# A change to a kernel

A Trainium2 kernel in raw Bass. Each change is traced through the code before it is run; then its result is given, and at the end why.

## The inputs

The reference program's inputs, by name, type and shape:

~~~text
L0_attn_x: float32 [4, 1024, 512]
L0_attn_conv_w: float32 [512, 1, 4]
L0_attn_conv_b: float32 [512]
L0_attn_xproj_w: float32 [160, 512]
L0_attn_dtproj_w: float32 [512, 128]
L0_attn_dtproj_b: float32 [512]
L0_attn_A_log: float32 [512, 16]
L0_attn_D_skip: float32 [512]
L0_ffn_Wg1: float32 [8, 512]
L0_ffn_Wg2: float32 [8, 8]
L0_ffn_Wup: float32 [8, 256, 512]
L0_ffn_bup: float32 [8, 256]
L0_ffn_Wdown: float32 [8, 512, 256]
L0_ffn_bdown: float32 [8, 512]
L0_c: float32 [4, 512]
L0_wmod: float32 [512, 3072]
~~~

## The kernel

This version passes the check below. Parts that the changes do not touch are left out, as marked.

~~~python
import concourse.bass as bass
from concourse import mybir
from contextlib import ExitStack
T, D, NS, NC = 4096, 512, 16, 8
CT, FT = 512, 256
NE, NM = 8, 16
AHEAD, A_END, LAG, DEFER = 2, 0.98, 3, 10
VAR = 0
Q1, Q2, QS = 0, 0, 0
WA, WB, WC = 0.9, 1.1, 1.4
EARLY, GAP, LOAD = 16, 3, 3
def adaln_kernel(nc, x, pvec, alog, ct, wmod, xpT, dtT, wg1T, wg2T, wupT, bup, wdT, bdn, out):
    f32, f32r, u32 = mybir.dt.float32, mybir.dt.float32r, mybir.dt.uint32
    ALU, ACT = mybir.AluOpType, mybir.ActivationFunctionType
    EPS = 1e-5
    ctx = ExitStack()
    with ctx:
        def sb(name, shape, dt=f32):
            return ctx.enter_context(nc.sbuf_tensor(name, shape, dt))
        ACC = sb("ACC", [128, 10, D])
        U = sb("U", [128, 4, CT])
        DELP = sb("DELP", [128, 2, 4, CT + 3])
        DEL = DELP[:, :, :, 3:CT + 3]
        DU = sb("DU", [128, 2, 4, CT])
        BR = sb("BR", [128, 2, CT])
        DB = sb("DB", [128, 3, CT])
        H = sb("H", [128, 2, 4, CT])
        G = sb("G", [128, 4, FT])
        TY = sb("TY", [128, 4 * FT])
        XH = sb("XH", [128, 4 * FT])
        TG = sb("TG", [NE, FT])
        TO = sb("TO", [128, D])
        TH = TY[:, 0:2 * FT].rearrange("p (s t) -> p s t", s=2)
        YS = TY[:, 2 * FT:4 * FT].rearrange("p (s t) -> p s t", s=2)
        SR = sb("SR", [128, 2, FT])
        H2H = sb("H2H", [128, 4, FT], f32r)
        H2L = sb("H2L", [128, 4, FT], f32r)
        WUH = sb("WUH", [128, 4, 2048], f32r)
        WUL = sb("WUL", [128, 4, 2048], f32r)
        WD = sb("WD", [128, NM, D])
        GB = sb("GB", [128, D])
        DAS = sb("DAS", [128, CT])
        XP = sb("XP", [128, 4, 160])
        DTP = sb("DTP", [128, D])
        PV = sb("PV", [128, 4, 7])
        BUP = sb("BUP", [128, NM])
        BUPH = sb("BUPH", [128, NM])
        AN = sb("AN", [128, 4, NS])
        CTX = sb("CTX", [128, 4, 4])
        SC = sb("SC", [128, 4, 4])
        MOD = sb("MOD", [128, 5, 4, 4])
        MT1 = sb("MT1", [128, 16])
        MT2 = sb("MT2", [128, 16])
        DGA = sb("DGA", [128, 4, 4])
        WG1 = sb("WG1", [128, 4, NE])
        WG2 = sb("WG2", [NE, NE])
        BDN = sb("BDN", [NE, D])
        ID = sb("ID", [128, 128])
        ONE = sb("ONE", [128, 1])
        MH = sb("MH", [128, 4])
        IO = sb("IO", [128, NE])
        CTM = sb("CTM", [128, 2, 4, NS])
        ST = sb("ST", [128, NS, 4])
        HC = sb("HC", [128, 4, 3])
        NA = [sb(f"NA{i}", [128, 4, k]) for i, k in enumerate((6, 2, 1, 1))]
        NF = [sb(f"NF{i}", [128, 2, k]) for i, k in enumerate((6, 2, 1, 1))]
        LG = sb("LG", [128, 2, NE])
        MX = sb("MX", [128, 2, NE])
        IX = sb("IX", [128, 2, NE], u32)
        IXF = sb("IXF", [128, 2, NE])
        DM = sb("DM", [128, 2])
        PE1 = sb("PE1", [128, 2])
        P1 = sb("P1", [128, 2])
        P2 = sb("P2", [128, 2])
        S1 = sb("S1", [128, 2, NE])
        S2 = sb("S2", [128, 2, NE])
        STT = sb("STT", [NE, 2, FT])
        banks = [ctx.enter_context(nc.psum_tensor(f"pb{i}", [128, 512], f32)) for i in range(8)]
        nb = 2 if VAR == 0 else 1
        DA = [b[:] for b in banks[0:nb]] + [DAS[:]]
        rings = {"h": banks[2:4] if VAR != 1 else banks[1:4], "u": banks[4:6] if VAR != 2 else [banks[1], banks[4], banks[5]]}
        DN = banks[6:8]
        ND = len(DA)
        bscr = nc.dram_tensor("bscr", [NC, NS, CT], f32).ap()
        sscr = nc.dram_tensor("sscr", [2 * NC, NE, FT], f32).ap()
        gscr = nc.dram_tensor("gscr", [4, D], f32).ap()
        sems = {e: ctx.enter_context(nc.semaphore(f"s_{e}")) for e in ("pe", "act", "dve", "pool")}
        queue = {e: [] for e in ("pe", "act", "dve", "pool", "sp")}
        count = {}
        tick = {}
        def after(e, names):
            for name in names:
                s, v = tick[name]
                queue[e].append(lambda eng, s=s, v=v: eng.wait_ge(s, v))
        def op(e, name, fn, *names):
            after(e, names)
            count[e] = count.get(e, 0) + 1
            tick[name] = (sems[e], count[e])
            queue[e].append(lambda eng: fn(eng).then_inc(sems[e], 1))
        def dma(sem, name, dst, src, *names):
            after("sp", names)
            if sem not in sems:
                sems[sem] = ctx.enter_context(nc.semaphore(f"s_{sem}"))
            count[sem] = count.get(sem, 0) + 16
            tick[name] = (sems[sem], count[sem])
            queue["sp"].append(lambda eng: eng.dma_start(dst, src).then_inc(sems[sem], 16))
        held = {r: [None] * len(rings[r]) for r in rings}
        turn = {r: len(rings[r]) - 1 for r in rings}
        def take(ring="u"):
            n = len(rings[ring])
            i = next(k % n for k in range(turn[ring] + 1, turn[ring] + n + 1) if held[ring][k % n] != "open")
            turn[ring] = i
            last = held[ring][i]
            held[ring][i] = "open"
            return (ring, i), rings[ring][i], () if last is None else last
        def give(i, *names):
            held[i[0]][i[1]] = names
        def mm(bank, name, pairs, *names, each=()):
            after("pe", names)
            n = len(pairs)
            for k, (l, r) in enumerate(pairs):
                after("pe", each[k:k + 1])
                if k < n - 1:
                    queue["pe"].append(lambda eng, l=l, r=r, k=k: eng.matmul(bank, l, r, start=k == 0, stop=False))
                else:
                    op("pe", name, lambda eng: eng.matmul(bank, l, r, start=n == 1, stop=True))
        def tp(dst, src, name, *names):
            k = src.shape[0]
            op("pe", name, lambda eng: eng.transpose(dst, src, ID[0:k, 0:k]), *names)
# ... lines 130 to 135 left out
                                          allow_small_or_imprecise_dtypes=True))
        x_v = x.rearrange("(c j p) d -> c p j d", p=128, j=4)
        wm_v = wmod.rearrange("(k p) (g n) -> g p k n", p=128, g=6)
        WDv = WD[:].rearrange("p (g k) d -> p g k d", g=4)
        where = [WDv[:, 0], WDv[:, 1], WDv[:, 2], WDv[:, 3], DEL[:, 1], DU[:, 1]]
        dma("c", "ctx", CTX[:], ct)
        dma("x", ("x", 0), DU[:, 0], x_v[0])
        dma("c2", "pv", PV[:], pvec)
        dma("wm1", ("wm", 1), where[1], wm_v[1])
        dma("wm0", ("wm", 0), where[0], wm_v[0])
        dma("c3", "alog", AN[:], alog)
        dma("c4", "xp", XP[:], xpT.rearrange("(k p) e -> p k e", p=128))
        dma("c5", "dtp", DTP[:], dtT)
        dma("wm2", ("wm", 2), where[2], wm_v[2])
        dma("wm4", ("wm", 4), where[4], wm_v[4])
        dma("wm5", ("wm", 5), where[5], wm_v[5])
        dma("wm3", ("wm", 3), where[3], wm_v[3])
        dma("xa0", ("xa", 0, 0), ACC[:, 0:2], x_v[0][:, 0:2])
        dma("xa1", ("xa", 0, 1), ACC[:, 4:6], x_v[0][:, 2:4])
        dma("c6", "wg1", WG1[:], wg1T.rearrange("(k p) e -> p k e", p=128))
# ... lines 156 to 161 left out
        op("dve", "sc", lambda e: e.tensor_scalar(SC[:], SC[:], 0.5, None, ALU.mult), "sc1")
        def clamp(src, dst, tmp, name, *names):
            op("dve", name + "a", lambda e: e.tensor_scalar(tmp, src, 0.0, 2.0, ALU.is_ge, ALU.mult), *names)
            op("dve", name + "b", lambda e: e.tensor_scalar(tmp, tmp, -1.0, None, ALU.add), name + "a")
            op("dve", name + "c", lambda e: e.tensor_tensor(dst, src, tmp, ALU.mult), name + "b")
            op("dve", name, lambda e: e.scalar_tensor_tensor(out=dst, in0=dst, scalar=0.25, in1=tmp, op0=ALU.max,
                                                             op1=ALU.mult), name + "c")
        def modulation(g, row, *names):
            box = {}
            def rows():
                i, bank, free = take()
                box["i"] = (i, bank)
                mm(bank[0:4, :], ("modp", g), [(SC[:, k, :], where[g][:, k, :]) for k in range(4)],
                   ("wm", g), "sc", *free)
            def copy():
                i, bank = box["i"]
                op("act", ("modr", g), lambda e: e.activation(row, bank[0:4, :], ACT.Copy), ("modp", g), *names)
                give(i, ("modr", g))
            def cols():
                i, bank, free = take()
                box["i"] = (i, bank)
                for dt in range(4):
                    tp(bank[:, dt * 4:dt * 4 + 4], row[:, dt * 128:dt * 128 + 128], ("modt", g, dt), ("modr", g), *free)
                    free = ()
            def store():
                i, bank = box["i"]
                dst = MOD[:, g].rearrange("p d b -> p (d b)")
                if g in (1, 4):
                    op("dve", ("mod", g), lambda e: e.tensor_scalar(dst, bank[:, 0:16], 1.0, None, ALU.add),
                       ("modt", g, 3))
                elif g == 2:
                    op("dve", "ga0", lambda e: e.tensor_copy(MT1[:], bank[:, 0:16]), ("modt", g, 3))
                    clamp(MT1[:], dst, MT2[:], "ga", "ga0")
                    op("dve", "dga", lambda e: e.tensor_tensor(
                        DGA[:], MOD[:, 2], PV[:, :, 6:7].to_broadcast([128, 4, 4]), ALU.mult), "ga", "pv")
                else:
                    op("dve", ("mod", g), lambda e: e.tensor_copy(dst, bank[:, 0:16]), ("modt", g, 3))
                give(i, "ga0" if g == 2 else ("mod", g))
            return [rows, copy, cols, store]
        GR0, GR1 = ACC[0:4, 8], ACC[0:4, 9]
        def gb_rows():
            i, bank, free = take()
            mm(bank[0:4, :], "gbp", [(SC[:, k, :], where[5][:, k, :]) for k in range(4)], ("wm", 5), "sc", *free)
            op("act", "gb0", lambda e: e.activation(GR0, bank[0:4, :], ACT.Copy), "gbp")
            give(i, "gb0")
        def gb_clamp():
            clamp(GR0, GR0, GR1, "gb", "gb0")
            dma("gs", "gs", gscr, GR0, "gb")
        def decay():
            op("act", "an0", lambda e: e.activation(AN[:], AN[:], ACT.Exp), "alog")
            op("dve", "an", lambda e: e.tensor_scalar(AN[:], AN[:], -1.0, None, ALU.mult), "an0")
        def late():
            op("dve", "buph", lambda e: e.tensor_scalar(BUPH[:], BUP[:], 0.5, None, ALU.mult), "bup")
        def gbload(b):
            w = () if b == 0 else (("to", 4 * b - 1, 1),)
            dma("gbl", ("gb", b), GB[:], gscr[b:b + 1, :].to_broadcast([128, D]), "gs", *w)
        def SA(g, dt, c):
            return MOD[:, g, dt, c // 2:c // 2 + 1]
        def PVc(dt, k):
            return PV[:, dt, k:k + 1]
        def weights():
            wu_v = wupT.rearrange("(k p) (h n) -> k h p n", p=128, h=2)
            def piece(i):
                k, h = divmod(i, 2)
                src, sl = (XH, TY)[h][:], slice(h * 1024, h * 1024 + 1024)
                dma(f"wu{h}", ("wu", i), src, wu_v[k, h], *((("wlo", i - 2),) if i > 1 else ()))
                op("act", ("whi", i), lambda e: e.activation(WUH[:, k, sl], src, ACT.Copy), ("wu", i))
                op("dve", ("wlo", i), lambda e: e.tensor_tensor(WUL[:, k, sl], src, WUH[:, k, sl].bitcast(f32),
                                                                ALU.subtract), ("whi", i), ("wu", i))
            def down_weights(g):
                dma(f"wd{g}", ("wd", g), WDv[:, g], wdT.rearrange("(g k p) o -> g p k o", p=128, k=4)[g], ("modp", g))
                if g == 0:
                    gbload(0)
            th = []
            for i in range(8):
                th.append((4, lambda i=i: piece(i)))
                if i < 4:
                    th.append((.1, lambda i=i: down_weights(i)))
            return th
        def tile_of(c, j):
            return ACC[:, 2 * (c % 2) + j] if j < 2 else ACC[:, 4 + 2 * (c % 3) + j - 2]
        def norm_stats(key, tiles, free, BS, MV, RS, NMR):
            n = len(tiles)
            def one(j):
                ap, w = tiles[j]
                op("dve", (key, "bs", j), lambda e: e.bn_stats(BS[:, j], ap), w, *free)
                op("dve", (key, "mv", j), lambda e: e.bn_aggr(MV[:, j], BS[:, j]), (key, "bs", j))
            def second():
                op("pool", (key, "r0"), lambda e: e.tensor_scalar(RS[:, 0:n, 0], MV[:, 0:n, 1], EPS, None, ALU.add),
                   (key, "mv", n - 1))
                op("pool", (key, "rs"), lambda e: e.tensor_tensor(RS[:, 0:n, 0], RS[:, 0:n, 0], MH[:, 0:n], ALU.pow),
                   (key, "r0"))
                op("pool", (key, "n0"), lambda e: e.tensor_tensor(NMR[:, 0:n, 0], MV[:, 0:n, 0], RS[:, 0:n, 0], ALU.mult),
                   (key, "rs"))
                op("pool", (key, "nm"), lambda e: e.tensor_scalar(NMR[:, 0:n, 0], NMR[:, 0:n, 0], -1.0, 1.0, ALU.mult,
                                                                  ALU.mult), (key, "n0"))
            return [lambda j=j: one(j) for j in range(n)] + [second]
        def load_x(c):
            dma("x", ("x", c), DU[:, c % 2], x_v[c],
                *(("gbp",) if c == 1 else (("dbu", c - 2, NS - 1, 3),)))
        def part_a(c):
            th = []
            a = c % 2
            HM, XN = DELP[:, a], DU[:, a]
            DTT, BCT = XN[:, 3], XN[0:32, 2]
            old = () if c < 2 else (("da", c - 2, NS - 1, 3), ("dbu", c - 2, NS - 1, 3))
            if c == 1:
                old = (("modp", 4),)
            if c > 1:
# ... lines 271 to 275 left out
            def xn(j):
                op("act", ("A", c, "xn", j), lambda e: e.activation(XN[:, j], XN[:, j], ACT.Identity,
                                                                    scale=NA[2][:, j], bias=NA[3][:, j]),
                   (("A", c), "nm"))
            for j in range(4):
                th.append((.7, lambda j=j: xn(j)))
            def pad():
                if c % 2:
                    op("pool", ("pad", c), lambda e: e.tensor_copy(HM[:, :, 0:3], HC[:]), ("hc", c - 1), *old)
                else:
                    op("pool", ("pad", c), lambda e: e.memset(HM[:, :, 0:3], 0.0), *old)
# ... lines 287 to 294 left out
            def ev(dt):
# ... lines 296 to 301 left out
                    op("pool", ("hc", c), lambda e: e.tensor_copy(HC[:], HM[:, :, 512:515]), ("A", c, "hm", 3),
                       *((("pad", c - 1),) if c > 1 else ()))
                w = (("flip", c - 1, -1, 3, 3),) if c > 0 else ()
                op("act", ("A", c, "u", dt, 3), lambda e: e.activation(U[:, dt], HM[:, dt, 3:515], ACT.Identity,
                                                                       scale=PVc(dt, 3), bias=PVc(dt, 4)),
                   ("A", c, "hm", dt), "pv", *w)
            def conv(dt, k):
                op("dve", ("A", c, "u", dt, k), lambda e: e.scalar_tensor_tensor(
                    out=U[:, dt], in0=HM[:, dt, k:k + 512], scalar=PVc(dt, k), in1=U[:, dt], op0=ALU.mult,
                    op1=ALU.add), ("A", c, "u", dt, k + 1), ("pad", c))
# ... lines 312 to 316 left out
                    for dt in (dp, dp + 1):
                        th.append((1, lambda dt=dt, k=k: conv(dt, k)))
            us = [("A", c, "u", dt, 0) for dt in range(4)]
            def proj():
                i, bank, free = take("h")
                mm(bank[0:32, :], ("A", c, "bcp"), [(XP[:, k, 128:160], U[:, k]) for k in range(4)], "xp", *free, each=us)
                box["bc"] = (i, bank)
            def proj1():
                i, bank, free = take("h")
                mm(bank[:], ("A", c, "dtp"), [(XP[:, k, 0:128], U[:, k]) for k in range(4)], *free)
                box["dt"] = (i, bank)
            def proj2():
                i, bank = box["bc"]
                op("act", ("A", c, "bct"), lambda e: e.activation(BCT, bank[0:32, :], ACT.Copy),
                   ("A", c, "bcp"), ("A", c, "tr", 3, 3))
                give(i, ("A", c, "bct"))
                dma("bw", ("bw", c), bscr[c], BCT[0:16, :], ("A", c, "bct"))
# ... lines 334 to 343 left out
            def proj4():
                i, bank = box["dt"]
                op("act", ("A", c, "dtt"), lambda e: e.activation(DTT, bank[:], ACT.Copy), ("A", c, "dtp"))
                give(i, ("A", c, "dtt"))
# ... lines 348 to 352 left out
            def dz(dt):
                i, bank, free = take("h")
                box["z", dt] = (i, bank)
                mm(bank[:], ("A", c, "dz", dt), [(DTP[:, dt * 128:dt * 128 + 128], DTT)], "dtp",
                   ("A", c, "dtt"), *free)
            def sp(dt):
                i, bank = box["z", dt]
                op("act", ("A", c, "ab", dt), lambda e: e.activation(XN[:, dt], bank[:], ACT.Abs, bias=PVc(dt, 5)),
                   ("A", c, "dz", dt), *((("bw", c), ("A", c, "ct", 3)) if dt == 2 else ()))
                op("dve", ("A", c, "m", dt), lambda e: e.tensor_scalar(DEL[:, a, dt], bank[:], PVc(dt, 5), 0.0,
                                                                       ALU.add, ALU.max), ("A", c, "ab", dt),
                   ("A", c, "u", dt, 0), *((("hc", c),) if c % 2 == 0 else ()))
                give(i, ("A", c, "ab", dt), ("A", c, "m", dt))
                op("act", ("A", c, "ex", dt), lambda e: e.activation(XN[:, dt], XN[:, dt], ACT.Exp, scale=-1.0),
                   ("A", c, "ab", dt))
# ... lines 368 to 370 left out
            def ln():
                for dt in range(4):
                    op("act", ("A", c, "ln", dt), lambda e, dt=dt: e.activation(XN[:, dt], XN[:, dt], ACT.Ln,
                                                                                bias=ONE[:, 0:1]),
                       ("A", c, "ex", dt), "one")
            th.append((4, ln))
            def fin(dt):
                op("pool", ("del", c, dt), lambda e: e.tensor_tensor(DEL[:, a, dt], DEL[:, a, dt], XN[:, dt],
                                                                     ALU.add), ("A", c, "ln", dt), ("A", c, "m", dt))
# ... lines 380 to 392 left out
        def want_br(N):
            while br_next[0] <= min(N, NC * NS - 1):
                M = br_next[0]
                c, n = divmod(M, NS)
                if ("bw", c) not in tick or (M >= 2 and ("dbu", *divmod(M - 2, NS), 3) not in tick):
                    return
                w = () if M < 2 else (("dbu", *divmod(M - 2, NS), 3),)
                dma(f"br{M % 2}", ("br", c, n), BR[:, M % 2], bscr[c, n:n + 1, :].to_broadcast([128, CT]),
                    ("bw", c), *w)
                br_next[0] += 1
        def flip(c, n, j, src, *ready):
            k, bank, w = take("h")
            for dt in range(4):
                tp(bank[:, dt * 128:dt * 128 + 128], src[:, dt, j * 128:j * 128 + 128], ("flip", c, n, j, dt),
                   *ready, *w)
                w = ()
            return k, bank
# ... lines 410 to 417 left out
        def load_acc(c, h):
            t = (4 + 2 * (c % 3)) if h else 2 * (c % 2)
            w = [("out", c - 2 - h, 2 * h + j) for j in range(2) if c >= 2 + h]
            if (c, h) == (2, 1):
                w = ["gs"]
            dma(f"xa{h}", ("xa", c, h), ACC[:, t:t + 2], x_v[c][:, 2 * h:2 * h + 2], *w)
        def feed(c, k):
            if k >= 4 * NS:
                c, k = c + 1, k - 4 * NS
            if c == NC or ("da", c, k // 4, k % 4) in tick or ("del", c, k % 4) not in tick:
                return
            n, dt = divmod(k, 4)
            a, kk = c % 2, (c * NS + n) * 4 + dt
            want_br(c * NS + n)
            w = () if kk < 3 else (("scan", *divmod((kk - 3) // 4, NS), (kk - 3) % 4),)
            v = () if kk < ND else (("scan", *divmod((kk - ND) // 4, NS), (kk - ND) % 4),)
            op("act", ("da", c, n, dt), lambda e: e.activation(DA[kk % ND], DEL[:, a, dt], ACT.Exp,
                                                               scale=AN[:, dt, n:n + 1]), ("del", c, dt), "an", *v)
            op("pool", ("dbu", c, n, dt), lambda e: e.tensor_tensor(DB[:, kk % 3], DU[:, a, dt],
                                                                    BR[:, (c * NS + n) % 2], ALU.mult),
               ("du", c, dt), ("br", c, n), *w)
        def scan(c, n, dt):
            kk = (c * NS + n) * 4 + dt
            ini = 0.0 if c % 2 == 0 else ST[:, n, dt:dt + 1]
            w = () if c * NS + n < 2 else (("flip", *divmod(c * NS + n - 2, NS), 3, 3),)
            if c * NS + n >= 2 and divmod(c * NS + n - 2, NS)[0] % 2 == 0:
                w += (("st", *divmod(c * NS + n - 2, NS)),)
            op("dve", ("scan", c, n, dt), lambda e: e.tensor_tensor_scan(
                H[:, n % 2, dt], DA[kk % ND], DB[:, kk % 3], ini, ALU.mult, ALU.add), ("da", c, n, dt),
               ("dbu", c, n, dt), *w, *((("st", c - 1, n),) if c % 2 else ()))
# ... lines 448 to 476 left out
        def state(c, n):
            op("act", ("st", c, n), lambda e: e.activation(ST[:, n], H[:, n % 2, :, CT - 1], ACT.Copy),
               ("scan", c, n, 3))
# ... lines 480 to 482 left out
        def part_f(c, s):
            th = []
            F = ("F", c, s)
# ... lines 486 to 488 left out
            th += norm_stats(F, [(tile_of(c, j0 + j), ("acc", c, NS - 1, j0 + j)) for j in range(2)],
                             () if cs == 0 else (("F", *divmod(cs - 1, 2), "xn", 1),), *NF)
            def xn(j):
                w = (("wlo", 7),) if cs == 0 else (("F", *divmod(cs - 1, 2), "hl"), ("F", *divmod(cs - 1, 2), "g1"))
                op("act", (*F, "xn", j), lambda e: e.activation(XN2[:, j], tile_of(c, j0 + j), ACT.Identity,
                                                                scale=NF[2][:, j], bias=NF[3][:, j]),
                   (F, "nm"), *w)
            th += [lambda: xn(0), lambda: xn(1)]
            def tr(h):
                i, bank, free = take()
                box[h] = (i, bank)
# ... lines 500 to 514 left out
            def split():
                pv = () if cs == 0 else (("up", cs - 1, NM - 1),)
                op("dve", (*F, "hh"), lambda e: e.tensor_copy(H2V[0], H2F), (*F, "h", 3), *pv)
                op("dve", (*F, "hl"), lambda e: e.tensor_tensor(H2V[1], H2F, H2V[0].bitcast(f32), ALU.subtract),
                   (*F, "hh"), *pv)
            def r1():
                i, bank, free = take()
                mm(bank[0:NE, 0:FT].rearrange("e (j t) -> e j t", j=2), (*F, "g1"),
                   [(WG1[:, k], H2F[:, k]) for k in range(4)], "wg1", (*F, "h", 3), *free)
                box["r1"] = (i, bank)
            def r12():
                i, bank = box["r1"]
                op("act", (*F, "tg"), lambda e: e.activation(TG[:], bank[0:NE, 0:FT], ACT.Tanh), (*F, "g1"))
                give(i, (*F, "tg"))
            def r2():
                i, bank, free = take()
                for j in range(2):
                    mm(bank[:, j * 8:j * 8 + 8], (*F, "g2", j), [(TG[:, j * 128:j * 128 + 128], WG2[:])], "wg2",
                       (*F, "tg"), *free)
                    free = ()
                box["r2"] = (i, bank)
            def r22():
                i, bank = box["r2"]
                op("dve", (*F, "lg"), lambda e: e.tensor_copy(LG[:].rearrange("p j e -> p (j e)"), bank[:, 0:16]),
                   (*F, "g2", 1))
                give(i, (*F, "lg"))
            def r3():
                for j in range(2):
                    op("dve", (*F, "mx", j), lambda e, j=j: e.max(MX[:, j], LG[:, j]), (*F, "lg"))
# ... lines 544 to 550 left out
            def r4():
                op("dve", (*F, "ixf"), lambda e: e.tensor_copy(IXF[:], IX[:]), (*F, "ix", 1))
                op("dve", (*F, "p0"), lambda e: e.tensor_scalar(P1[:], PE1[:], 1.0, None, ALU.add), (*F, "e1"))
            def r41():
                op("dve", (*F, "p1"), lambda e: e.reciprocal(P1[:], P1[:]), (*F, "p0"))
            def r42():
                op("dve", (*F, "p2"), lambda e: e.tensor_tensor(P2[:], PE1[:], P1[:], ALU.mult), (*F, "p1"))
                for j in range(2):
                    op("dve", (*F, "s1", j), lambda e, j=j: e.tensor_scalar(
                        S1[:, j], IO[:], IXF[:, j, 0:1], P1[:, j:j + 1], ALU.is_equal, ALU.mult), (*F, "p1"),
                       (*F, "ixf"), "io")
            def r43():
                for j in range(2):
                    op("dve", (*F, "s2", j), lambda e, j=j: e.tensor_scalar(
                        S2[:, j], IO[:], IXF[:, j, 1:2], P2[:, j:j + 1], ALU.is_equal, ALU.mult), (*F, "p2"))
            def r44():
                op("dve", (*F, "s"), lambda e: e.tensor_tensor(S1[:], S1[:], S2[:], ALU.add), (*F, "s2", 1),
                   (*F, "s1", 1))
            def r5():
                i, bank, free = take()
                for j in range(2):
                    tp(bank[0:NE, j * 128:j * 128 + 128], S1[:, j], (*F, "st", j), (*F, "s"), *free)
                    free = ()
                box["r5"] = (i, bank)
            def r52():
                i, bank = box["r5"]
                pv = () if cs < 2 else (("sw", cs - 2), ("bm", cs - 2, 1))
                op("act", (*F, "stt"), lambda e: e.activation(STT[:, s], bank[0:NE, 0:FT], ACT.Copy), (*F, "st", 1),
                   *pv)
                give(i, (*F, "stt"))
                dma("sw", ("sw", cs), sscr[cs], STT[:, s], (*F, "stt"))
            def srload(e):
                w = (("ys", cs, 2 * (e - 2) + 1),) if e >= 2 else (() if cs == 0 else (("ys", cs - 1, 2 * e + 13),))
                dma(f"sr{e % 2}", ("sr", cs, e), SR[:, e % 2], sscr[cs, e:e + 1, :].to_broadcast([128, FT]),
                    ("sw", cs), *w)
            pre = th + [r1, r12, r2, r22, r3, r31, r4, r41, r42, r43, r44, r5, r52]
            def up(m):
                i, bank, free = take()
                box["u", m] = (i, bank)
# ... lines 590 to 593 left out
                mm(bank[:, 0:FT], ("up", cs, m), pairs, (*F, "hh"), (*F, "hl"), ("wlo", 7), *free)
            def act1(m):
                i, bank = box["u", m]
                w = () if cs * NM + m < 2 else (("g", *divmod(cs * NM + m - 2, NM)),)
                op("act", ("th", cs, m), lambda e: e.activation(TH[:, m % 2], bank[:, 0:FT], ACT.Tanh, scale=0.5,
                                                                bias=BUPH[:, m:m + 1]), ("up", cs, m), "buph", *w, *((("wlo", 7),) if cs == 0 else ()))
                op("dve", ("ys", cs, m), lambda e: e.scalar_tensor_tensor(
                    out=YS[:, m % 2], in0=bank[:, 0:FT], scalar=BUP[:, m:m + 1], in1=SR[:, (m // 2) % 2],
                    op0=ALU.add, op1=ALU.mult), ("th", cs, m), ("sr", cs, m // 2), *w)
                give(i, ("th", cs, m), ("ys", cs, m))
                if m % 2 and m // 2 + 2 < NE:
                    srload(m // 2 + 2)
            def act2(m):
                op("act", ("t1", cs, m), lambda e: e.activation(TH[:, m % 2], TH[:, m % 2], ACT.Copy, scale=0.5,
                                                                bias=0.5), ("th", cs, m))
                w = () if cs * NM + m < 4 else (("dn", *divmod(cs * NM + m - 4, NM), 1),)
                op("pool", ("g", cs, m), lambda e: e.tensor_tensor(G[:, m % 4], TH[:, m % 2], YS[:, m % 2], ALU.mult),
                   ("t1", cs, m), ("ys", cs, m), *w)
            def down(m, half):
                for j in (half,):
                    if m == 0:
                        w = () if cs == 0 else (("to", cs - 1, j),)
                        op("pe", ("bm", cs, j), lambda eng, j=j: eng.matmul(
                            DN[j][:], STT[:, s, j * 128:j * 128 + 128], BDN[:], start=True, stop=False),
                           "bdn", (*F, "stt"), *w)
                    op("pe", ("dn", cs, m, j), lambda eng, j=j: eng.matmul(
                        DN[j][:], G[:, m % 4, j * 128:j * 128 + 128], WD[:, m], start=False, stop=m == NM - 1),
                       ("g", cs, m), ("wd", m // 4))
            def post(j):
                op("dve", ("to", cs, j), lambda e: e.tensor_tensor(TO[:], DN[j][:], GB[:], ALU.mult),
                   ("dn", cs, NM - 1, j), ("gb", c // 2), *((("fin", cs - 1 + j, 1 - j),) if cs + j else ()))
                acc = tile_of(c, j0 + j)
                op("pool", ("fin", cs, j), lambda e: e.tensor_tensor(acc, acc, TO[:], ALU.add), ("to", cs, j))
                r0 = c * CT + (j0 + j) * 128
                dma(f"o{j0 + j}", ("out", c, j0 + j), out[r0:r0 + 128, :], acc, ("fin", cs, j))
            def finish():
                for j in range(2):
                    post(j)
                if cs % 4 == 3 and cs // 4 < 3:
                    gbload(cs // 4 + 1)
                if c + 2 + s < NC:
                    load_acc(c + 2 + s, s)
            return pre, split, srload, up, act1, act2, down, finish
        parts = [part_f(*divmod(cs, 2)) for cs in range(2 * NC)]
        stream = weights()
        marks = [len(stream)]
        for f in parts[0][0]:
            stream.append((1, f))
        def step(M):
            def at(k):
                return (parts[k // NM], k % NM) if 0 <= k < 2 * NC * NM else (None, 0)
            def a1():
                q, k = at(M - 1)
                if q:
                    q[4](k)
                if M % NM == 0 and at(M)[0]:
                    at(M)[0][2](1)
            def a2():
                q, k = at(M - 2)
                if q:
                    q[5](k)
            def sp():
                q, k = at(M)
                if q and k == 0:
                    q[1]()
                    q[2](0)
            def dn(h):
                q, k = at(M - LAG)
                if q:
                    q[6](k, h)
                    if h and k == NM - 1:
                        q[7]()
            def up():
                q, k = at(M)
                if q:
                    q[3](k)
            own = [[lambda: dn(0)], [lambda: dn(1)], [up], []]
            own[Q2].insert(0, a2)
            own[Q1].insert(0, a1)
            own[QS].insert(0, sp)
            own[2] += own.pop()
            return own
        for M in range(2 * NC * NM + LAG):
            cs, m = divmod(M, NM)
            start_at = NM - DEFER if cs % 2 else NM - EARLY
            if m == start_at and cs + 1 < 2 * NC:
                nxt = list(parts[cs + 1][0])
                per = len(nxt) / (NM - start_at)
# ... lines 682 to 700 left out
                done += w
                state_of["at"] += 1
        start = [t for _, t in part_a(0)]
        R = [TO[0:4, :], G[0:4, 0:2].rearrange("p a t -> p (a t)"), G[0:4, 2:4].rearrange("p a t -> p (a t)")]
        m1, m0, m2, m4, m3 = (modulation(1, R[0]), modulation(0, R[1]), modulation(2, R[2]),
                              modulation(4, R[0], ("modt", 1, 3)), modulation(3, R[1], ("modt", 0, 3)))
        start = (start[:10] + [decay] + m1[:2] + m0[:2] + m1[2:] + m0[2:] + start[10:19] + m2[:2] + start[19:22] + m2[2:3] +
                 [gb_rows, lambda: load_x(1)] + start[22:31] + m2[3:] + [gb_clamp] + start[31:33] +
                 [lambda: want_br(1)] + m4[:1] + start[33:36] + m4[1:2] + start[36:39] + m4[2:3] + start[39:45] + m4[3:] +
                 m3[:1] + start[45:49] + m3[1:3] + start[49:] + m3[3:] + [late])
# ... lines 711 to 718 left out
            def background(part):
                run_to(c, part)
                while box[0] < len(ath) and box[1] < total * min(1.0, part / A_END):
                    ath[box[0]][1]()
                    box[1] += ath[box[0]][0]
                    box[0] += 1
# ... lines 725 to 733 left out
        def _(eng):
            for f in queue["sp"]:
                f(eng)
        @block.gpsimd
        def _(eng):
            for f in queue["pool"]:
                f(eng)
        @block.scalar
        def _(eng):
            for f in queue["act"]:
                f(eng)
        @block.vector
        def _(eng):
            for f in queue["dve"]:
                f(eng)
        @block.tensor
        def _(eng):
            for f in queue["pe"]:
                f(eng)
def kernel(L0_attn_x, L0_attn_conv_w, L0_attn_conv_b, L0_attn_xproj_w, L0_attn_dtproj_w, L0_attn_dtproj_b,
# ... lines 754 to 758 left out
    def col(a):
        return np.asarray(a).reshape(4, 128, -1).transpose(1, 0, 2)
# ... lines 761 to 779 left out
    for name, a in ins.items():
        a = np.ascontiguousarray(a)
        arrays[f"in_{name}"] = a
        args.append(nc.dram_tensor(f"in_{name}", a.shape, mybir.dt.from_np(a.dtype), kind="ExternalInput").ap())
    args.append(nc.dram_tensor("out_0", (T, D), mybir.dt.float32, kind="ExternalOutput").ap())
# ... lines 785 to 788 left out
~~~

## The check

Each version is built for the chip and then run in the instruction-level simulator with its race detector on. The run must end, and the outputs must be finite and agree with the reference within bounds. A version can fail by a data race, a semaphore race, a deadlock, NaN or inf, wrong values, a read of memory that it has not written, or a refusal by the build. The simulator fills memory that was never written with NaN and refuses most reads of bytes that still belong to an earlier tile. The race detector takes semaphore waits and drains, with what follows from them, as order. Queue order serves between TensorE's matmuls and transposes, except in the row-tile case below; on another engine it does not order a compute instruction's write after an earlier compute instruction's read, whatever the distance. It also counts as data races, when nothing orders them, two engines on one PSUM bank and 32-partition quadrant, reads included; two matmuls from different row tiles of one tiling mode into one bank and quadrant; and two Pool instructions in which different Q7 cores both read or both write the same 16 partitions, the cores being counted from each operand's start partition. A wait on an engine's compute instruction covers its earlier compute instructions. Most reads of SBUF or PSUM bytes last written under another tensor's name are refused, padding included.

## Change 1, to the kernel above

~~~diff
--- before.py
+++ after.py
@@ -4,8 +4,10 @@
 T, D, NS, NC = 4096, 512, 16, 8
 CT, FT = 512, 256
 NE, NM = 8, 16
-AHEAD, A_END, LAG, DEFER = 2, 0.98, 3, 10
+AHEAD, A_END, LAG, DEFER = 2, 0.98, 4, 10
 VAR = 0
+Q3 = 0
+DL = 10
 Q1, Q2, QS = 0, 0, 0
 WA, WB, WC = 0.9, 1.1, 1.4
 EARLY, GAP, LOAD = 16, 3, 3
@@ -25,10 +27,10 @@
         BR = sb("BR", [128, 2, CT])
         DB = sb("DB", [128, 3, CT])
         H = sb("H", [128, 2, 4, CT])
-        G = sb("G", [128, 4, FT])
+        GH = sb("GH", [128, 2, FT], f32r)
+        GL = sb("GL", [128, 2, FT], f32r)
         TY = sb("TY", [128, 4 * FT])
         XH = sb("XH", [128, 4 * FT])
-        TG = sb("TG", [NE, FT])
         TO = sb("TO", [128, D])
         TH = TY[:, 0:2 * FT].rearrange("p (s t) -> p s t", s=2)
         YS = TY[:, 2 * FT:4 * FT].rearrange("p (s t) -> p s t", s=2)
@@ -37,11 +39,10 @@
         H2L = sb("H2L", [128, 4, FT], f32r)
         WUH = sb("WUH", [128, 4, 2048], f32r)
         WUL = sb("WUL", [128, 4, 2048], f32r)
-        WD = sb("WD", [128, NM, D])
+        WDH = sb("WDH", [128, NM, D], f32r)
+        WDL = sb("WDL", [128, 3, D], f32r)
         GB = sb("GB", [128, D])
         DAS = sb("DAS", [128, CT])
-        XP = sb("XP", [128, 4, 160])
-        DTP = sb("DTP", [128, D])
         PV = sb("PV", [128, 4, 7])
         BUP = sb("BUP", [128, NM])
         BUPH = sb("BUPH", [128, NM])
@@ -74,7 +75,7 @@
         P2 = sb("P2", [128, 2])
         S1 = sb("S1", [128, 2, NE])
         S2 = sb("S2", [128, 2, NE])
-        STT = sb("STT", [NE, 2, FT])
+        STT = sb("STT", [NE, FT])
         banks = [ctx.enter_context(nc.psum_tensor(f"pb{i}", [128, 512], f32)) for i in range(8)]
         nb = 2 if VAR == 0 else 1
         DA = [b[:] for b in banks[0:nb]] + [DAS[:]]
@@ -83,6 +84,7 @@
         ND = len(DA)
         bscr = nc.dram_tensor("bscr", [NC, NS, CT], f32).ap()
         sscr = nc.dram_tensor("sscr", [2 * NC, NE, FT], f32).ap()
+        wscr = nc.dram_tensor("wscr", [NM, 128, D], f32).ap()
         gscr = nc.dram_tensor("gscr", [4, D], f32).ap()
         sems = {e: ctx.enter_context(nc.semaphore(f"s_{e}")) for e in ("pe", "act", "dve", "pool")}
         queue = {e: [] for e in ("pe", "act", "dve", "pool", "sp")}
@@ -136,20 +138,16 @@
                                           allow_small_or_imprecise_dtypes=True))
         x_v = x.rearrange("(c j p) d -> c p j d", p=128, j=4)
         wm_v = wmod.rearrange("(k p) (g n) -> g p k n", p=128, g=6)
-        WDv = WD[:].rearrange("p (g k) d -> p g k d", g=4)
-        where = [WDv[:, 0], WDv[:, 1], WDv[:, 2], WDv[:, 3], DEL[:, 1], DU[:, 1]]
+        where = [H[:, 1], H[:, 0], ACC[:, 6:10], H[:, 0], DEL[:, 1], DU[:, 1]]
         dma("c", "ctx", CTX[:], ct)
         dma("x", ("x", 0), DU[:, 0], x_v[0])
         dma("c2", "pv", PV[:], pvec)
         dma("wm1", ("wm", 1), where[1], wm_v[1])
         dma("wm0", ("wm", 0), where[0], wm_v[0])
         dma("c3", "alog", AN[:], alog)
-        dma("c4", "xp", XP[:], xpT.rearrange("(k p) e -> p k e", p=128))
-        dma("c5", "dtp", DTP[:], dtT)
         dma("wm2", ("wm", 2), where[2], wm_v[2])
         dma("wm4", ("wm", 4), where[4], wm_v[4])
         dma("wm5", ("wm", 5), where[5], wm_v[5])
-        dma("wm3", ("wm", 3), where[3], wm_v[3])
         dma("xa0", ("xa", 0, 0), ACC[:, 0:2], x_v[0][:, 0:2])
         dma("xa1", ("xa", 0, 1), ACC[:, 4:6], x_v[0][:, 2:4])
         dma("c6", "wg1", WG1[:], wg1T.rearrange("(k p) e -> p k e", p=128))
@@ -198,7 +196,9 @@
                     op("dve", ("mod", g), lambda e: e.tensor_copy(dst, bank[:, 0:16]), ("modt", g, 3))
                 give(i, "ga0" if g == 2 else ("mod", g))
             return [rows, copy, cols, store]
-        GR0, GR1 = ACC[0:4, 8], ACC[0:4, 9]
+        GR0, GR1 = ACC[0:4, 2], ACC[0:4, 3]
+        def last_group():
+            dma("wm3", ("wm", 3), where[3], wm_v[3], ("modp", 1))
         def gb_rows():
             i, bank, free = take()
             mm(bank[0:4, :], "gbp", [(SC[:, k, :], where[5][:, k, :]) for k in range(4)], ("wm", 5), "sc", *free)
@@ -228,16 +228,24 @@
                 op("act", ("whi", i), lambda e: e.activation(WUH[:, k, sl], src, ACT.Copy), ("wu", i))
                 op("dve", ("wlo", i), lambda e: e.tensor_tensor(WUL[:, k, sl], src, WUH[:, k, sl].bitcast(f32),
                                                                 ALU.subtract), ("whi", i), ("wu", i))
-            def down_weights(g):
-                dma(f"wd{g}", ("wd", g), WDv[:, g], wdT.rearrange("(g k p) o -> g p k o", p=128, k=4)[g], ("modp", g))
-                if g == 0:
+            def down_piece(i):
+                src = (XH, TY)[i % 2][:].rearrange("p (m d) -> p m d", m=2)
+                ms = range(2 * i, 2 * i + 2)
+                free = [("wdlo", m - 4) for m in ms] if i > 1 else [("wlo", 6 + i)]
+                dma(f"wu{i % 2}", ("wd", i), src, wdT.rearrange("(i m p) o -> i p m o", p=128, m=2)[i], *free)
+                op("act", ("wdhi", i), lambda e: e.activation(WDH[:, 2 * i:2 * i + 2], src, ACT.Copy), ("wd", i))
+                for m in ms:
+                    op("dve", ("wdlo", m), lambda e, m=m: e.tensor_tensor(
+                        WDL[:, m % 3], src[:, m % 2], WDH[:, m].bitcast(f32), ALU.subtract), ("wdhi", i), ("wd", i),
+                       *((("wls", m - 3),) if m > 2 else ()))
+                    dma(f"ws{m % 3}", ("wls", m), wscr[m], WDL[:, m % 3].bitcast(f32), ("wdlo", m))
+                if i == 0:
                     gbload(0)
-            th = []
-            for i in range(8):
-                th.append((4, lambda i=i: piece(i)))
-                if i < 4:
-                    th.append((.1, lambda i=i: down_weights(i)))
-            return th
+            return [(4, lambda i=i: piece(i)) for i in range(8)] + [(4, lambda i=i: down_piece(i)) for i in range(8)]
+        def load_lo(k):
+            if k < 2 * NC * NM:
+                w = [("wls", 13 + k % 3 if 13 + k % 3 < 16 else 15), ("wls", k)] if k < 3 else [("dn", *divmod(k - 3, NM), 1)]
+                dma(f"wl{k % 3}", ("wl", k), WDL[:, k % 3].bitcast(f32), wscr[k % NM], *w)
         def tile_of(c, j):
             return ACC[:, 2 * (c % 2) + j] if j < 2 else ACC[:, 4 + 2 * (c % 3) + j - 2]
         def norm_stats(key, tiles, free, BS, MV, RS, NMR):
@@ -264,6 +272,8 @@
             a = c % 2
             HM, XN = DELP[:, a], DU[:, a]
             DTT, BCT = XN[:, 3], XN[0:32, 2]
+            XP = XN[:, 0:2].rearrange("p k t -> p (k t)")[:, 0:640].rearrange("p (k e) -> p k e", k=4)
+            DTP = DEL[:, a, 3]
             old = () if c < 2 else (("da", c - 2, NS - 1, 3), ("dbu", c - 2, NS - 1, 3))
             if c == 1:
                 old = (("modp", 4),)
@@ -302,6 +312,8 @@
                     op("pool", ("hc", c), lambda e: e.tensor_copy(HC[:], HM[:, :, 512:515]), ("A", c, "hm", 3),
                        *((("pad", c - 1),) if c > 1 else ()))
                 w = (("flip", c - 1, -1, 3, 3),) if c > 0 else ()
+                if dt == 3:
+                    dma("c4", ("xp", c), XP, xpT.rearrange("(k p) e -> p k e", p=128), ("A", c, "tr", 3, 3))
                 op("act", ("A", c, "u", dt, 3), lambda e: e.activation(U[:, dt], HM[:, dt, 3:515], ACT.Identity,
                                                                        scale=PVc(dt, 3), bias=PVc(dt, 4)),
                    ("A", c, "hm", dt), "pv", *w)
@@ -317,9 +329,12 @@
                     for dt in (dp, dp + 1):
                         th.append((1, lambda dt=dt, k=k: conv(dt, k)))
             us = [("A", c, "u", dt, 0) for dt in range(4)]
+            def load_dtp():
+                dma("c5", ("dtpw", c), DTP, dtT, *us, *((("hc", c),) if c % 2 == 0 else ()))
+            th.append((.1, load_dtp))
             def proj():
                 i, bank, free = take("h")
-                mm(bank[0:32, :], ("A", c, "bcp"), [(XP[:, k, 128:160], U[:, k]) for k in range(4)], "xp", *free, each=us)
+                mm(bank[0:32, :], ("A", c, "bcp"), [(XP[:, k, 128:160], U[:, k]) for k in range(4)], ("xp", c), *free, each=us)
                 box["bc"] = (i, bank)
             def proj1():
                 i, bank, free = take("h")
@@ -353,7 +368,7 @@
             def dz(dt):
                 i, bank, free = take("h")
                 box["z", dt] = (i, bank)
-                mm(bank[:], ("A", c, "dz", dt), [(DTP[:, dt * 128:dt * 128 + 128], DTT)], "dtp",
+                mm(bank[:], ("A", c, "dz", dt), [(DTP[:, dt * 128:dt * 128 + 128], DTT)], ("dtpw", c),
                    ("A", c, "dtt"), *free)
             def sp(dt):
                 i, bank = box["z", dt]
@@ -418,8 +433,10 @@
         def load_acc(c, h):
             t = (4 + 2 * (c % 3)) if h else 2 * (c % 2)
             w = [("out", c - 2 - h, 2 * h + j) for j in range(2) if c >= 2 + h]
-            if (c, h) == (2, 1):
+            if (c, h) == (1, 0):
                 w = ["gs"]
+            if (c, h) in ((1, 1), (2, 1)):
+                w = [("modp", 2)]
             dma(f"xa{h}", ("xa", c, h), ACC[:, t:t + 2], x_v[c][:, 2 * h:2 * h + 2], *w)
         def feed(c, k):
             if k >= 4 * NS:
@@ -430,7 +447,7 @@
             a, kk = c % 2, (c * NS + n) * 4 + dt
             want_br(c * NS + n)
             w = () if kk < 3 else (("scan", *divmod((kk - 3) // 4, NS), (kk - 3) % 4),)
-            v = () if kk < ND else (("scan", *divmod((kk - ND) // 4, NS), (kk - ND) % 4),)
+            v = (("modt", 3, 3),) if kk < ND else (("scan", *divmod((kk - ND) // 4, NS), (kk - ND) % 4),)
             op("act", ("da", c, n, dt), lambda e: e.activation(DA[kk % ND], DEL[:, a, dt], ACT.Exp,
                                                                scale=AN[:, dt, n:n + 1]), ("del", c, dt), "an", *v)
             op("pool", ("dbu", c, n, dt), lambda e: e.tensor_tensor(DB[:, kk % 3], DU[:, a, dt],
@@ -440,6 +457,8 @@
             kk = (c * NS + n) * 4 + dt
             ini = 0.0 if c % 2 == 0 else ST[:, n, dt:dt + 1]
             w = () if c * NS + n < 2 else (("flip", *divmod(c * NS + n - 2, NS), 3, 3),)
+            if c == 0 and n < 2:
+                w += (("modp", 3 - 3 * n),)
             if c * NS + n >= 2 and divmod(c * NS + n - 2, NS)[0] % 2 == 0:
                 w += (("st", *divmod(c * NS + n - 2, NS)),)
             op("dve", ("scan", c, n, dt), lambda e: e.tensor_tensor_scan(
@@ -489,7 +508,7 @@
             th += norm_stats(F, [(tile_of(c, j0 + j), ("acc", c, NS - 1, j0 + j)) for j in range(2)],
                              () if cs == 0 else (("F", *divmod(cs - 1, 2), "xn", 1),), *NF)
             def xn(j):
-                w = (("wlo", 7),) if cs == 0 else (("F", *divmod(cs - 1, 2), "hl"), ("F", *divmod(cs - 1, 2), "g1"))
+                w = (("wlo", 7), ("wdlo", 15), ("wdlo", 13)) if cs == 0 else (("F", *divmod(cs - 1, 2), "hl"), ("F", *divmod(cs - 1, 2), "g1"))
                 op("act", (*F, "xn", j), lambda e: e.activation(XN2[:, j], tile_of(c, j0 + j), ACT.Identity,
                                                                 scale=NF[2][:, j], bias=NF[3][:, j]),
                    (F, "nm"), *w)
@@ -524,12 +543,13 @@
                 box["r1"] = (i, bank)
             def r12():
                 i, bank = box["r1"]
-                op("act", (*F, "tg"), lambda e: e.activation(TG[:], bank[0:NE, 0:FT], ACT.Tanh), (*F, "g1"))
+                op("act", (*F, "tg"), lambda e: e.activation(STT[:], bank[0:NE, 0:FT], ACT.Tanh), (*F, "g1"),
+                   *((("sw", cs - 1), ("bm", cs - 1, 1)) if cs else ()))
                 give(i, (*F, "tg"))
             def r2():
                 i, bank, free = take()
                 for j in range(2):
-                    mm(bank[:, j * 8:j * 8 + 8], (*F, "g2", j), [(TG[:, j * 128:j * 128 + 128], WG2[:])], "wg2",
+                    mm(bank[:, j * 8:j * 8 + 8], (*F, "g2", j), [(STT[:, j * 128:j * 128 + 128], WG2[:])], "wg2",
                        (*F, "tg"), *free)
                     free = ()
                 box["r2"] = (i, bank)
@@ -574,11 +594,11 @@
                 box["r5"] = (i, bank)
             def r52():
                 i, bank = box["r5"]
-                pv = () if cs < 2 else (("sw", cs - 2), ("bm", cs - 2, 1))
-                op("act", (*F, "stt"), lambda e: e.activation(STT[:, s], bank[0:NE, 0:FT], ACT.Copy), (*F, "st", 1),
+                pv = ((*F, "g2", 1),)
+                op("act", (*F, "stt"), lambda e: e.activation(STT[:], bank[0:NE, 0:FT], ACT.Copy), (*F, "st", 1),
                    *pv)
                 give(i, (*F, "stt"))
-                dma("sw", ("sw", cs), sscr[cs], STT[:, s], (*F, "stt"))
+                dma("sw", ("sw", cs), sscr[cs], STT[:], (*F, "stt"))
             def srload(e):
                 w = (("ys", cs, 2 * (e - 2) + 1),) if e >= 2 else (() if cs == 0 else (("ys", cs - 1, 2 * e + 13),))
                 dma(f"sr{e % 2}", ("sr", cs, e), SR[:, e % 2], sscr[cs, e:e + 1, :].to_broadcast([128, FT]),
@@ -594,9 +614,9 @@
                 mm(bank[:, 0:FT], ("up", cs, m), pairs, (*F, "hh"), (*F, "hl"), ("wlo", 7), *free)
             def act1(m):
                 i, bank = box["u", m]
-                w = () if cs * NM + m < 2 else (("g", *divmod(cs * NM + m - 2, NM)),)
+                w = () if cs * NM + m < 2 else (("gl", *divmod(cs * NM + m - 2, NM)),)
                 op("act", ("th", cs, m), lambda e: e.activation(TH[:, m % 2], bank[:, 0:FT], ACT.Tanh, scale=0.5,
-                                                                bias=BUPH[:, m:m + 1]), ("up", cs, m), "buph", *w, *((("wlo", 7),) if cs == 0 else ()))
+                                                                bias=BUPH[:, m:m + 1]), ("up", cs, m), "buph", *w, *((("wdlo", 15),) if cs == 0 else ()))
                 op("dve", ("ys", cs, m), lambda e: e.scalar_tensor_tensor(
                     out=YS[:, m % 2], in0=bank[:, 0:FT], scalar=BUP[:, m:m + 1], in1=SR[:, (m // 2) % 2],
                     op0=ALU.add, op1=ALU.mult), ("th", cs, m), ("sr", cs, m // 2), *w)
@@ -606,19 +626,28 @@
             def act2(m):
                 op("act", ("t1", cs, m), lambda e: e.activation(TH[:, m % 2], TH[:, m % 2], ACT.Copy, scale=0.5,
                                                                 bias=0.5), ("th", cs, m))
-                w = () if cs * NM + m < 4 else (("dn", *divmod(cs * NM + m - 4, NM), 1),)
-                op("pool", ("g", cs, m), lambda e: e.tensor_tensor(G[:, m % 4], TH[:, m % 2], YS[:, m % 2], ALU.mult),
-                   ("t1", cs, m), ("ys", cs, m), *w)
-            def down(m, half):
-                for j in (half,):
-                    if m == 0:
-                        w = () if cs == 0 else (("to", cs - 1, j),)
-                        op("pe", ("bm", cs, j), lambda eng, j=j: eng.matmul(
-                            DN[j][:], STT[:, s, j * 128:j * 128 + 128], BDN[:], start=True, stop=False),
-                           "bdn", (*F, "stt"), *w)
-                    op("pe", ("dn", cs, m, j), lambda eng, j=j: eng.matmul(
-                        DN[j][:], G[:, m % 4, j * 128:j * 128 + 128], WD[:, m], start=False, stop=m == NM - 1),
-                       ("g", cs, m), ("wd", m // 4))
+                op("pool", ("g", cs, m), lambda e: e.tensor_tensor(YS[:, m % 2], TH[:, m % 2], YS[:, m % 2], ALU.mult),
+                   ("t1", cs, m), ("ys", cs, m))
+            def act3(m):
+                w = () if cs * NM + m < 2 else (("dn", *divmod(cs * NM + m - 2, NM), 1),)
+                op("act", ("gh", cs, m), lambda e: e.activation(GH[:, m % 2], YS[:, m % 2], ACT.Copy), ("g", cs, m), *w)
+                op("dve", ("gl", cs, m), lambda e: e.tensor_tensor(GL[:, m % 2], YS[:, m % 2],
+                                                                   GH[:, m % 2].bitcast(f32), ALU.subtract),
+                   ("gh", cs, m), ("g", cs, m), *w)
+            def down(m, j):
+                if m == 0:
+                    w = () if cs == 0 else (("to", cs - 1, j),)
+                    op("pe", ("bm", cs, j), lambda eng: eng.matmul(
+                        DN[j][:], STT[:, j * 128:j * 128 + 128], BDN[:], start=True, stop=False),
+                       "bdn", (*F, "stt"), *w)
+                after("pe", (("gh", cs, m), ("gl", cs, m), ("wl", cs * NM + m)))
+                tj = slice(j * 128, j * 128 + 128)
+                for l, w in ((GH[:, m % 2, tj], WDH[:, m]), (GL[:, m % 2, tj], WDH[:, m])):
+                    queue["pe"].append(lambda eng, l=l, w=w: eng.matmul(DN[j][:], l, w, start=False, stop=False))
+                op("pe", ("dn", cs, m, j), lambda eng: eng.matmul(
+                    DN[j][:], GH[:, m % 2, tj], WDL[:, (cs * NM + m) % 3], start=False, stop=m == NM - 1))
+                if j == 1:
+                    load_lo(cs * NM + m + 3)
             def post(j):
                 op("dve", ("to", cs, j), lambda e: e.tensor_tensor(TO[:], DN[j][:], GB[:], ALU.mult),
                    ("dn", cs, NM - 1, j), ("gb", c // 2), *((("fin", cs - 1 + j, 1 - j),) if cs + j else ()))
@@ -633,9 +662,10 @@
                     gbload(cs // 4 + 1)
                 if c + 2 + s < NC:
                     load_acc(c + 2 + s, s)
-            return pre, split, srload, up, act1, act2, down, finish
+            return pre, split, srload, up, act1, act2, down, finish, act3
         parts = [part_f(*divmod(cs, 2)) for cs in range(2 * NC)]
         stream = weights()
+        stream += [(1, lambda: [load_lo(k) for k in range(3)])]
         marks = [len(stream)]
         for f in parts[0][0]:
             stream.append((1, f))
@@ -652,6 +682,10 @@
                 q, k = at(M - 2)
                 if q:
                     q[5](k)
+            def a3():
+                q, k = at(M - 3)
+                if q:
+                    q[8](k)
             def sp():
                 q, k = at(M)
                 if q and k == 0:
@@ -669,13 +703,14 @@
                     q[3](k)
             own = [[lambda: dn(0)], [lambda: dn(1)], [up], []]
             own[Q2].insert(0, a2)
-            own[Q1].insert(0, a1)
+            own[Q3].insert(0, a3)
+            own[Q1].insert(0 if Q1 != Q3 else 1, a1)
             own[QS].insert(0, sp)
             own[2] += own.pop()
             return own
         for M in range(2 * NC * NM + LAG):
             cs, m = divmod(M, NM)
-            start_at = NM - DEFER if cs % 2 else NM - EARLY
+            start_at = NM - (DEFER if cs < 2 * NC - 3 else DL) if cs % 2 else NM - EARLY
             if m == start_at and cs + 1 < 2 * NC:
                 nxt = list(parts[cs + 1][0])
                 per = len(nxt) / (NM - start_at)
@@ -701,10 +736,10 @@
                 done += w
                 state_of["at"] += 1
         start = [t for _, t in part_a(0)]
-        R = [TO[0:4, :], G[0:4, 0:2].rearrange("p a t -> p (a t)"), G[0:4, 2:4].rearrange("p a t -> p (a t)")]
+        R = [TO[0:4, :], DAS[0:4, :], TY[0:4, 0:D]]
         m1, m0, m2, m4, m3 = (modulation(1, R[0]), modulation(0, R[1]), modulation(2, R[2]),
                               modulation(4, R[0], ("modt", 1, 3)), modulation(3, R[1], ("modt", 0, 3)))
-        start = (start[:10] + [decay] + m1[:2] + m0[:2] + m1[2:] + m0[2:] + start[10:19] + m2[:2] + start[19:22] + m2[2:3] +
+        start = (start[:10] + [decay] + m1[:2] + [last_group] + m0[:2] + m1[2:] + m0[2:] + start[10:19] + m2[:2] + start[19:22] + m2[2:3] +
                  [gb_rows, lambda: load_x(1)] + start[22:31] + m2[3:] + [gb_clamp] + start[31:33] +
                  [lambda: want_br(1)] + m4[:1] + start[33:36] + m4[1:2] + start[36:39] + m4[2:3] + start[39:45] + m4[3:] +
                  m3[:1] + start[45:49] + m3[1:3] + start[49:] + m3[3:] + [late])
~~~

### Trace

1. The hunks, in order.
- Constants: `LAG` 3 to 4, new `Q3`, `DL`.
- Buffers: `G`, `TG`, `WD`, `XP`, `DTP` go. `GH`, `GL`, `WDH`, `WDL` (three slots, f32r) arrive. `STT` shrinks to one slot, and DRAM `wscr` [16, 128, 512] is new.
- `where`: modulation weights of groups 0 to 3 move to `H` and `ACC[:, 6:10]`; groups 4 and 5 stay in `DEL[:, 1]` and `DU[:, 1]`. `wm3` is loaded later by `last_group`, and `GR0`/`GR1` move to ACC 2 and 3.
- `down_piece`, `load_lo`: down weights are split into high and low parts. The low parts go out to `wscr` and return through `WDL`, semaphores `ws0..2` and `wl0..2`.
- `part_a`: `XP` is laid in `XN[:, 0:2]` and `DTP` in `DEL[:, a, 3]`, both reloaded per chunk.
- `load_acc`, `feed`, `scan`: new first-use waits.
- `part_f`: `STT` doubles as the gate tanh. `act3` and a new `down` use three f32r products.
- `step`: `a3` is added. `R` rows move to `DAS` and `TY`, and `last_group` joins `start`.

2. Space. Per partition, `G` 4096, `TG` 1024, `XP` 2560, `DTP` 2048 and half of `STT` 1024 go, 10752 in all. `GH` 2048, `GL` 2048 and `WDL` 6144 arrive, 10240 in all. `WDH` equals `WD`. The total falls by 512 bytes, so no space fault arises.

3. Does `wm3` overwrite `H[:, 0]` while group 1 is read? `last_group` waits `("modp", 1)`, the last matmul on that buffer. The first scans wait `("modp", 3 - 3 * n)`: n=0 waits group 3 for `H[:, 0]`, n=1 waits group 0 for `H[:, 1]`. Both closed.

4. ACC. Chunk 1's second half uses slots 6, 7 and chunk 2's uses 8, 9; both wait `("modp", 2)`. Chunk 1's first half uses 2, 3 and waits `gs`, the DMA reading `GR0`, which follows the clamp that uses `GR1`. The call sites of these early loads are left out.

5. The rows in `R`. `DAS` holds rows 0 and 3; row 3's copy waits `("modt", 0, 3)`, and `da` with kk=0..2 waits `("modt", 3, 3)`. `TY` holds row 2, and `piece(1)` loads `TY` with no wait of its own. Is it ordered? `load_x(1)` on the same issuing queue waits `gbp`, a TensorE instruction placed after the transposes `("modt", 2, dt)`. That wait covers them, and `piece(1)` is issued later.

6. `XP`. The load waits `("A", c, "tr", 3, 3)`, the last transpose of `XN`. The next writer of `XN[:, 0]` is the Abs in `sp(0)`, which waits dz 0, queued after bcp and dtp on TensorE. Width 4*160=640 fits in 1024. The `c4` semaphore is raised again only after the next chunk's transposes, which follow bcp that waited on the previous value.

7. `DTP`. `load_dtp` waits all four `("A", c, "u", dt, 0)` and `hc` on even chunks, so the readers of `HM[:, 3]` are done. `m` for dt=3 overwrites it after `ab` 3, which waits dz 3. This closes for even and odd chunks. The shift of `start` by one entry moves only thunks after the convolutions; modulation steps keep their relative order.

8. `down_piece` staging. i=0 uses `XH` and waits wlo 6; i=1 uses `TY` and waits wlo 7. i=2 gives m=4, 5 and waits wdlo 0, 1, the readers of piece 0. i=7 waits wdlo 10, 11, piece 5 on `TY`. The staging is ordered, high copies included, since wdlo waits wdhi.

9. `WDL` during splitting. `wdlo` m writes slot m % 3 and waits `("wls", m - 3)`: m=3 waits the store of m=0, and m=15 waits 12, both slot 0. The last stores are therefore m=13 from slot 1, m=14 from slot 2 and m=15 from slot 0. No `wdlo` waits for those three.

10. First `load_lo` calls, k=0, 1, 2: do they wait for the last reader of their slot? The wait is `("wls", 13 + k % 3 ...), ("wls", k)`.
- k=0 writes slot 0 and waits stores 13 and 0. Slot 0's last reader is store 15.
- k=1 writes slot 1 and waits stores 14 and 1. Its reader is 13, already waited by k=0 on the same queue.
- k=2 writes slot 2 and waits stores 15 and 2. Its reader is 14, already waited by k=1.
Only k=0 is open.

11. Can something else order store 15 before load 0? Store 15 is on `ws0`, value 16*6=96. `("wls", 0)` is 16 on `ws0`, and `("wls", 13)` is on `ws1`. The printed waiters on wls are wdlo up to 12 and the three loads. Waiting `wdlo` 15 proves the data was written to `WDL`, not that the store has read it. Both DMAs go out from SP, but the Trainium skill's DMA page says placing DMAs on one queue does not substitute for a completion semaphore and that nothing orders them across the 16 engines. DMA store 15 reads `WDL[:, 0]` while DMA load 0 may write it: a write after a read with no order. This is met in the first background stream, on every schedule.

12. Later loads: k=3 waits `("dn", 0, 0, 1)`, the last product on slot 0; k=255 waits item 252's. `wscr[0]` is read after store 0. Stores 3 to 12 were waited by wdlo, and 13 to 15 by loads 0 to 2. These are ordered.

13. `act3` at M: it needs g of M-3, queued by `a2` at M-1. Inserts give the order `sp`, `a3`, `a1`, `a2`, so `ys` of M-1 finds gl of M-3. `gh` m waits dn m-2, which is queued one step earlier under `LAG` 4. `down` for M-4 finds its gh and gl.

14. `STT`: the tanh waits `sw` and `bm` of cs-1, and the later copy waits g2 of its own pass. `bm` of cs-1 is queued at its step 4. For even cs-1 the thunks start at step 0, spread over 16 steps, and r12 falls near step 7. The exact spacing is left out, but nothing printed contradicts it.

15. `down` operands: `GH`, `GL`, `WDH`, `WDL` are all f32r, and each bank opens with `bm`, `start=True`. Every queued wait names an earlier instruction, so no cycle forms.

16. Weighing: the one fault that the printed lines establish is step 10, the reload of `WDL` slot 0 without a wait on store 15. It does not depend on timing. The values could well survive in practice, but the race detector is expected to report the pair of DMAs first. The forecast is a data race.

Verdict before the run: it fails with a data race (chance of passing: 7 in 100).

### Result

The version passed the check.

## Why change 1 passed

A near version failed with a data race:

~~~text
RaceCondition: Single-core race (core 0)
WRITE(DAS) without proper synchronization with prior op READ(DAS) which is PE instruction #73, but this WRITE is only synchronized with PE instructions through #72.
Prior Instruction I-18846 :  PE Matmult wait:S[s_dve]>=40 out=[dt.float32@pb4_set:[[512, 128], [1, 4]]] in=[dt.float32@ID_set:[[128, 4], [1, 4]], dt.float32@DAS_set:[[512, 4], [1, 128]]] start_tensor_calc=True stop_tensor_calc=True is_transpose=True tile_size=(32, 128) tile_position=(0, 0)  update:S[s_pe]++1
[cut]
~~~

From that version to this one:

~~~diff
--- before.py
+++ after.py
@@ -448,5 +448,5 @@
             want_br(c * NS + n)
             w = () if kk < 3 else (("scan", *divmod((kk - 3) // 4, NS), (kk - 3) % 4),)
-            v = () if kk < ND else (("scan", *divmod((kk - ND) // 4, NS), (kk - ND) % 4),)
+            v = (("modt", 3, 3),) if kk < ND else (("scan", *divmod((kk - ND) // 4, NS), (kk - ND) % 4),)
             op("act", ("da", c, n, dt), lambda e: e.activation(DA[kk % ND], DEL[:, a, dt], ACT.Exp,
                                                                scale=AN[:, dt, n:n + 1]), ("del", c, dt), "an", *v)
~~~

The change puts modulation rows 0 and 3 in `DAS[0:4, :]`, yet `DAS` is also the third `DA` slot. For kk=2, `feed` makes ScalarE write all of `DAS` with `("da", 0, 0, 2)`. Its other waits are `"an"`, which is queued long before, and `("del", c, dt)`, which reaches no TensorE instruction later than the dz products, while `m3[1:3]` queues group 3's transposes after `start[45:49]`. So an explicit wait is needed: `v = (("modt", 3, 3),) if kk < ND`. Group 3 is the last user of that row, and its own copy already waits `("modt", 0, 3)`.

The near version had `()` there. Its message names a TensorE transpose reading `DAS` as instruction #73 and a later write of `DAS` covered only through #72. The message does not name the writer; likely it is that `da`, and #73 is likely `("modt", 3, 0)`, the first of four. In the earlier passing kernel the row lay in `G`, so `DAS` had no such reader.

The rule comes from the check and the message: a write needs a semaphore-established order after another engine's earlier read. The pass also shows that load 0 after store 15 is accepted by the detector; the printed waits do not explain this, so likely it takes the order of the two DMAs from their shared queue.

The trace in hindsight. Steps 11 and 16 went wrong. Steps 10 and 11 read `("wls", 13 + k % 3 ...), ("wls", k)` correctly: load 0 waits `ws1` for store 13 and `ws0` only to 16, not 96. Steps 11 and 16 then assumed that a missing completion wait must be reported, "on every schedule". The run reported nothing.

Step 11 also cited only half of the Trainium skill's DMA page. That page says that within one queue of one SDMA engine descriptors start in order, and that a completed later descriptor means the earlier one has finished reading, though not writing. Here the earlier DMA reads and the later writes, both from SP, over the same 128 partitions of one slot. That made the hazard weaker than a read after a write and should have lowered the certainty. The page still advises a completion wait, and the pass settles nothing about the chip; that pair is not run there.

Step 5 closed `DAS` with the right line. The "about 26" thunks of step 14 cannot be counted from the print.

To carry over. When a scratch row moves into a buffer that a ring also uses, check that the ring's first writer waits for the row's last reader. For two DMAs on one queue, separate a write after a read from a read after a write before calling a race certain.
